# A change to a kernel

A Trainium2 kernel in Tile for eight cores. Each change is traced through the code before it is run; then its result is given, and at the end why.

## The inputs

From the reference program:

~~~python
kernel_name = 'mk_adaln_d1_jaxref_r8_7ec6e3'
~~~

The reference program's inputs, by name, type and shape, before any split over the cores:

~~~text
L0_attn_hidden_states: bfloat16 [4, 1024, 256]
L0_attn_W_qkv: bfloat16 [256, 8192]
L0_attn_W_z: bfloat16 [256, 4096]
L0_attn_W_b: bfloat16 [256, 32]
L0_attn_W_a: bfloat16 [256, 32]
L0_attn_conv_w: bfloat16 [8192, 4]
L0_attn_conv_b: bfloat16 [8192]
L0_attn_dt_bias: bfloat16 [32]
L0_attn_A_log: bfloat16 [32]
L0_attn_norm_gamma: bfloat16 [128]
L0_attn_W_out: bfloat16 [4096, 256]
L0_ffn_w_gate_up: bfloat16 [2048, 256]
L0_ffn_w_down: bfloat16 [256, 1024]
L0_c: bfloat16 [4, 256]
L0_wmod: bfloat16 [256, 1536]
~~~

## The kernel

This version passes the check below. Parts that the changes do not touch are left out, as marked.

~~~python
import concourse.bass as bass
from concourse import mybir
from concourse.libnrt import PhysicalAddress
from concourse.kernels.custom_comms.operand import DstId, remote_transfer
from concourse.kernels.custom_comms.subchip_allgather import NODE, plan
BF = mybir.dt.bfloat16
F32 = mybir.dt.float32
A = mybir.AluOpType
F = mybir.ActivationFunctionType
BIG = 30000.0
NH = 16
NC = 8
def input_shard_spec():
    b = ("core_a", "core_b")
    return {
        "L0_attn_hidden_states": (b, None, None),
        "L0_c": (b, None),
        "L0_attn_W_z": (None, "hbm"),
        "L0_attn_W_b": (None, "hbm"),
        "L0_attn_W_a": (None, "hbm"),
        "L0_attn_W_out": ("hbm", None),
        "L0_attn_dt_bias": ("hbm",),
        "L0_attn_A_log": ("hbm",),
    }
def kernel(tc, ins, outs):
    nc = tc.nc
    V, S, G, T, D = nc.vector, nc.scalar, nc.gpsimd, nc.tensor, nc.sync
# ... lines 28 to 30 left out
    part_d = nc.dram_tensor("part_d", [1024, 256], BF)
    import contextlib
    with contextlib.ExitStack() as es:
        pool = lambda name, bufs=1, **k: es.enter_context(tc.tile_pool(name=name, bufs=bufs, **k))
# ... lines 35 to 38 left out
        PSN = {"x": 3, "b": 2, "y": 2}
        def psum(tag, dt=F32, cols=512):
            return ps.tile([128, cols], dt, name=tag, tag=tag, bufs=PSN[tag])
        nwp = pool("nw")
        I32 = mybir.dt.int32
        def rsqrt(out, x, n, tag="f"):
            t = nwp.tile([128, 32], I32, name="nw_t" + tag, bufs=1)
            u = nwp.tile([128, 32], F32, name="nw_u" + tag, bufs=1)
            V.tensor_scalar(t[:, 0:n], x.bitcast(I32), 1, None, A.logical_shift_right)
            V.tensor_scalar(t[:, 0:n], t[:, 0:n], -1.0, 1597463007.0, A.mult, A.add)
            y = t[:, 0:n].bitcast(F32)
            for it in range(3):
                V.tensor_tensor(u[:, 0:n], y, y, A.mult)
                V.scalar_tensor_tensor(u[:, 0:n], u[:, 0:n], -0.5, x, A.mult, A.mult)
                V.scalar_tensor_tensor(out if it == 2 else y, u[:, 0:n], 1.5, y, A.add, A.mult)
        def weave(*items):
            live = [[g, float(n), 0, bg] for g, n, bg in [(i + (False,))[:3] for i in items]]
            while any(not l[3] for l in live):
                l = min(live, key=lambda l: (l[2] + 1) / l[1])
                try:
                    next(l[0])
                    l[2] += 1
                except StopIteration:
                    live.remove(l)
        def chain(*gens):
            for g in gens:
                yield from g
        ident = cp.tile([128, 128], BF, name="ident")
        ident_f = cp.tile([128, 128], F32, name="ident_f")
        ones_b = cp.tile([128, 128], BF, name="ones_b")
        mask_big = cp.tile([128, 128], BF, name="mask_big")
        cbv = cp.tile([128, 128], BF, name="cbv")
        onehot = lambda c: ident[:, c:c + 1].to_broadcast([128, 128])
        TT = [cp.tile([128, NH, 128], BF, name=f"TT{i}") for i in range(2)]
        WS = [cp.tile([128, NH, 128], BF, name=f"W{i}") for i in range(2)]
        mask16 = cp.tile([128, 4, 16], BF, name="mask16")
        Y0 = [cp.tile([128, 8, 4, 32], BF, name=f"Y0_{i}") for i in range(2)]
        Yd = [cp.tile([128, 576], BF, name=f"Yd_{i}") for i in range(2)]
        Y2d = cp.tile([128, 576], BF, name="Y2d")
        rnP = cp.tile([128, 128], F32, name="rnP")
        rstP = cp.tile([128, 128], F32, name="rstP")
        ssb = ps.tile([128, 512], F32, name="ssb", tag="ss", bufs=1)
        d2s = [dr.tile([2, 64, 32, 32], BF, name=f"d2_{i}") for i in range(2)]
        e_d = [dr.tile([128, NH, 128], BF, name=f"e_d{n}") for n in range(NC)]
        cT = cp.tile([128, 2], BF, name="cT")
        wqk = cp.tile([128, 2, 2048], BF, name="wqk")
        wv = cp.tile([128, 2, 2048], BF, name="wv")
        wz = cp.tile([128, 2, 2048], BF, name="wz")
        wout = cp.tile([128, NH, 256], BF, name="wout")
        cwf = cp.tile([128, 32, 4], F32, name="cwf")
        cbqf = cp.tile([128, 16], F32, name="cbqf")
        hT = cp.tile([128, 2, 1027], BF, name="hT")
        modc = cp.tile([128, 4, 2], F32, name="modc")
        gbB = cp.tile([128, 256], BF, name="gbB")
        gaB = cp.tile([128, 256], F32, name="gaB")
        tails = cp.tile([128, 32, 3], BF, name="tails")
        diag = cp.tile([128, 64, 128], BF, name="diag")
        diagv = cp.tile([128, 64, 128], BF, name="diagv")
        gamC = cp.tile([128, 128], F32, name="gamC")
        dj = cp.tile([128, 128], BF, name="dj")
        neG = cp.tile([128, 128], F32, name="neG")
        rows_d = dr.tile([128, 4, 2, 128], BF, name="rows_d")
        expg_d = dr.tile([128, 128], BF, name="expg_d")
        es2 = es
        stg = es2.enter_context(tc.tile_pool(name="stg", bufs=2))
        QK, VT, AT, PT, RQ, D2, OG, OB = {}, {}, {}, {}, {}, {}, {}, {}
        def proj_raw(w, t, t0, s):
            cp_ = V.tensor_copy if s == 0 and w is wv else S.copy
            dst = stg.tile([128, 2, 259], BF, name="raw", bufs=4)
            pr = psum("y")
# ... lines 109 to 118 left out
        def proj_qk(s, gt=None):
            qk = stg.tile([128, 16, 256], BF, name="qk", bufs=3)
# ... lines 121 to 123 left out
            pnS = stg.tile([128, 2, 16], F32, name="pnS", bufs=1)
            def raw(t):
                raws[t] = proj_raw(wqk, t, 0, s)
                if s == 0:
                    for i in range(8):
                        V.tensor_scalar(diag[:, 4 * t + i, :], ident[:], cwf[:, t + i // 4, i % 4:i % 4 + 1], None, A.mult)
            def conv(t):
                pc = pcs[t] = psum("b" if s == 0 else "y")
                for j in range(2):
                    for i in range(4):
                        T.matmul(pc[:, 256 * j:256 * j + 256], lhsT=diag[:, 4 * (t + j) + i, :], rhs=raws[t][:, j, 3 - i:259 - i], start=(i == 0), stop=(i == 3))
            def act(t):
                for j in range(2):
                    S.activation(qk[:, t + j, :], pcs[t][:, 256 * j:256 * j + 256], F.Silu, bias=cbqf[:, t + j:t + j + 1])
            def norm(t):
                sq = stg.tile([128, 2, 256], BF, name="sqk", bufs=1)
                V.tensor_tensor(sq[:], qk[:, t:t + 2, :], qk[:, t:t + 2, :], A.mult)
                pn = psum("y")
                for cc in range(2):
                    for j in range(2):
                        c0 = cc * 2 + j
                        T.matmul(pn[:, c0:c0 + 1], lhsT=sq[:, j, cc * 128:cc * 128 + 128], rhs=ones_b[:, 0:1], start=True, stop=True)
                V.tensor_copy(pnS[:, :, t:t + 2], pn[:, 0:4].rearrange("p (a b) -> p a b", a=2))
            if s == 0:
                ops = dict(r=raw, c=conv, a=act, n=norm, g=lambda t: next(gt))
                for o in "r0 r2 r4 g g r6 c0 a0 c2 g r8 a2 c4 n0 r10 a4 c6 n2 g r12 a6 c8 n4 r14 a8 c10 n6 a10 c12 n8 a12 c14 n10 a14 n12 n14 g".split():
                    ops[o[0]](int(o[1:] or 0))
                    yield
            else:
                for t in range(0, 24, 2):
                    if t < 16:
# ... lines 155 to 163 left out
            rn0 = stg.tile([128, 2, 16], F32, name="rn0", bufs=1)
            rn1 = stg.tile([128, 2, 16], F32, name="rn1", bufs=1)
            rq = stg.tile([128, 2, 2, 8], F32, name="rq", bufs=3)
            RQ[s] = rq
            pn = pnS
            V.tensor_scalar(rn0[:, :, 0:8], pn[:, :, 0:8], 128.0, 128e-6, A.mult, A.add)
            V.tensor_scalar(rn0[:, :, 8:16], pn[:, :, 8:16], 1e-6, None, A.add)
            rsqrt(rn1[:].rearrange("p a b -> p (a b)"), rn0[:].rearrange("p a b -> p (a b)"), 32, "q")
            V.tensor_copy(rq[:, 0, :, :], rn1[:, :, 0:8])
# ... lines 173 to 177 left out
            rT = stg.tile([128, 128], BF, name="rT", bufs=1)
            V.tensor_copy(rT[:], prt)
            yield
            for cc in range(2):
                for t in range(0, 8, 4):
                    pb = psum("y")
                    for j in range(4):
                        T.matmul(pb[:, j * 128:j * 128 + 128], lhsT=onehot(cc * 8 + t + j), rhs=rT[:], start=True, stop=True)
                    kk = qk[:, 8 + t:12 + t, cc * 128:cc * 128 + 128]
                    V.tensor_tensor(kk, kk, pb[:].rearrange("p (a b) -> p a b", a=4), A.mult)
                    yield
        with tc.tile_pool(name="setup", bufs=1) as sp:
            cbq = sp.tile([128, 16], BF, name="cbq")
            ones_f = sp.tile([128, 128], F32, name="ones_f")
            upper_f = sp.tile([128, 128], F32, name="upper_f")
            upper = sp.tile([128, 128], BF, name="upper")
            mask_t = sp.tile([128, 64], F32, name="mask_t")
            mask_u = sp.tile([128, 64], F32, name="mask_u")
            wab = sp.tile([128, 2, 32], BF, name="wab")
            cwq = sp.tile([128, 32, 4], BF, name="cwq")
            gam = sp.tile([128, 1], BF, name="gam")
            gamf = sp.tile([128, 1], F32, name="gamf")
            dtb = sp.tile([128, NH], BF, name="dtb")
            alb = sp.tile([128, NH], BF, name="alb")
            wmod = sp.tile([128, 2, 1536], BF, name="wmod")
            xt = sp.tile([128, 8, 256], BF, name="xt")
            seta = stg.tile([128, 16, 256], BF, name="qk", bufs=3)[:].rearrange("p a (b c) -> p (a b) c", b=2)
            SETS = [(seta[:, 0:16, :], seta[:, 16:32, :]),
                    tuple(stg.tile([128, NH, 128], BF, name="pP", bufs=4)[:] for _ in range(2))]
            zt = stg.tile([128, NH, 128], BF, name="at", bufs=2)
            G.memset(zt[:], 0.0)
            z_d = dr.tile([128, NH, 128], BF, name="z_d")
            D.dma_start(out=cT[:], in_=c_d[0:1, :].rearrange("o (k p) -> p (o k)", p=128))
            S.dma_start(out=xt[:], in_=x_d[0, :, :].rearrange("(t p) d -> p t d", p=128))
            D.dma_start(out=wmod[:], in_=ins["L0_wmod"][:, :].rearrange("(k p) n -> p k n", p=128))
            for j in range(2):
                D.dma_start(out=wqk[:, :, 1024 * j:1024 * j + 1024],
                            in_=wqkv[:, bass.ds(half * 1024 + 2048 * j, 1024)].rearrange("(k p) n -> p k n", p=128))
                D.dma_start(out=cwq[:, 8 * j:8 * j + 8, :],
                            in_=cw[bass.ds(half * 1024 + 2048 * j, 1024), :].rearrange("(t p) k -> p t k", p=128))
                D.dma_start(out=cbq[:, 8 * j:8 * j + 8],
                            in_=cb[bass.ds(half * 1024 + 2048 * j, 1024)].rearrange("(t p) -> p t", p=128))
            S.dma_start(out=wab[:, :, 0:16], in_=ins["L0_attn_W_a"][:, :].rearrange("(k p) n -> p k n", p=128))
            S.dma_start(out=wab[:, :, 16:32], in_=ins["L0_attn_W_b"][:, :].rearrange("(k p) n -> p k n", p=128))
            S.dma_start(out=dtb[:], in_=ins["L0_attn_dt_bias"][:].unsqueeze(0).to_broadcast([128, NH]))
            S.dma_start(out=alb[:], in_=ins["L0_attn_A_log"][:].unsqueeze(0).to_broadcast([128, NH]))
            S.dma_start(out=gam[:], in_=ins["L0_attn_norm_gamma"][:].unsqueeze(1))
            D.dma_start(out=cwq[:, 16:32, :], in_=cw[bass.ds(half * 2048 + 4096, 2048), :].rearrange("(t p) k -> p t k", p=128))
            D.dma_start(out=wv[:], in_=wqkv[:, bass.ds(half * 2048 + 4096, 2048)].rearrange("(k p) n -> p k n", p=128))
            D.dma_start(out=wout[:], in_=ins["L0_attn_W_out"][:, :].rearrange("(h p) n -> p h n", p=128))
            D.dma_start(out=z_d[:, :, :], in_=zt[:])
            D.dma_start(out=wz[:], in_=ins["L0_attn_W_z"][:, :].rearrange("(k p) n -> p k n", p=128))
            for t in (*TT, *WS):
                D.dma_start(out=t[:], in_=z_d[:, :, :])
            for t in d2s:
                D.dma_start(out=t[:, :, :, :].rearrange("w (a b) c d -> (w a) (b c d)", a=64), in_=zt[:].rearrange("p a b -> p (a b)")[:, 0:1024])
            G.memset(ones_f[:], 1.0)
            G.affine_select(out=ident_f[:], in_=ones_f[:], pattern=[[-1, 128]], compare_op=A.is_equal, fill=0.0, base=0, channel_multiplier=1)
            G.affine_select(out=upper_f[:], in_=ones_f[:], pattern=[[1, 128]], compare_op=A.is_ge, fill=0.0, base=0, channel_multiplier=-1)
            G.affine_select(out=mask_t[:], in_=ones_f[:, 0:64], pattern=[[-32, 4], [0, 16]], compare_op=A.is_ge, fill=0.0, base=-16, channel_multiplier=1)
            G.affine_select(out=mask_u[:], in_=mask_t[:], pattern=[[32, 4], [0, 16]], compare_op=A.is_ge, fill=0.0, base=31, channel_multiplier=-1)
            G.tensor_copy(mask16[:].rearrange("p a b -> p (a b)"), mask_u[:])
            for t in (tails, rnP, rstP, *Y0, *Yd, Y2d):
                G.memset(t[:], 0.0)
            V.tensor_copy(ident[:], ident_f[:])
            V.tensor_copy(upper[:], upper_f[:])
            V.memset(ones_b[:], 1.0)
            V.memset(hT[:, :, 0:3], 0.0)
            V.memset(cbv[:], 0.0)
            D.dma_start(out=cbv[0:16, :], in_=cb[bass.ds(half * 2048 + 4096, 2048)].rearrange("(h c) -> h c", c=128))
            V.tensor_scalar(mask_big[:], upper[:], BIG, -BIG, A.mult, A.add)
            sc = sp.tile([128, 2], BF, name="sc")
            S.activation(sc[:], cT[:], F.Silu)
            eA = sp.tile([128, NH], F32, name="eA")
            S.activation(eA[:], alb[:], F.Exp)
            scb = sp.tile([128, 2, 128], BF, name="scb")
            V.tensor_copy(scb[:], sc[:].unsqueeze(2).to_broadcast([128, 2, 128]))
            st = sp.tile([128, 8, 6], F32, name="st")
            mv = sp.tile([128, 8, 2], F32, name="mv")
            rs = sp.tile([128, 8], F32, name="rs")
            rs0 = sp.tile([128, 8], F32, name="rs0")
            for t in range(8):
                V.bn_stats(st[:, t, :], xt[:, t, :])
                V.bn_aggr(mv[:, t, :], st[:, t, :])
            V.tensor_scalar(rs0[:], mv[:, :, 1], 1e-5, None, A.add)
            rsqrt(rs[:], rs0[:], 8)
            pm = psum("x")
            for m, blk in enumerate((0, 1, 3, 4)):
                for k2 in range(2):
                    col = m * 2 + k2
                    for k in range(2):
                        T.matmul(pm[:, col:col + 1], lhsT=wmod[:, k, blk * 256 + k2 * 128: blk * 256 + k2 * 128 + 128], rhs=sc[:, k:k + 1],
                                 start=(k == 0), stop=(k == 1))
            V.tensor_copy(modc[:].rearrange("p a b -> p (a b)"), pm[:, 0:8])
            V.tensor_scalar(modc[:, 1, :], modc[:, 1, :], 1.0, None, A.add)
            V.tensor_scalar(modc[:, 3, :], modc[:, 3, :], 1.0, None, A.add)
            xn = sp.tile([128, 8, 256], BF, name="xn")
            for g in range(2):
                for t in range(4 * g, 4 * g + 4):
                    V.tensor_scalar(xn[:, t, :], xt[:, t, :], mv[:, t, 0:1], rs[:, t:t + 1], A.subtract, A.mult)
                for k in range(2):
                    pt = psum("x", BF, 1024)
                    for t in range(4):
                        T.transpose(pt[:, t * 128:t * 128 + 128], xn[:, 4 * g + t, k * 128:k * 128 + 128], ident[:])
                    S.activation(hT[:, k, 3 + g * 512:3 + g * 512 + 512], pt[:, 0:512], F.Identity,
                                 scale=modc[:, 1, k:k + 1], bias=modc[:, 0, k:k + 1])
# ... lines 284 to 286 left out
            def gates():
# ... lines 288 to 292 left out
                ab = sp.tile([128, 8, 32], F32, name="ab")
                V.tensor_tensor(ab[:, :, 0:16], pab[:, 0:256].rearrange("p (c n) -> p c n", c=8)[:, :, 0:16],
                                dtb[:].unsqueeze(1).to_broadcast([128, 8, 16]), A.add)
                V.tensor_scalar(ab[:, :, 16:32], pab[:, 0:256].rearrange("p (c n) -> p c n", c=8)[:, :, 16:32], -1.0, None, A.mult)
                yield
                ax = sp.tile([128, 8, 32], F32, name="ax")
# ... lines 299 to 301 left out
                V.scalar_tensor_tensor(ab[:].rearrange("p a b -> p (a b)"), ab[:].rearrange("p a b -> p (a b)"), 0.0,
                                       ax[:].rearrange("p a b -> p (a b)"), A.max, A.add)
                gg = sp.tile([128, 8, NH], F32, name="gg")
                V.tensor_tensor(gg[:], ab[:, :, 0:16], eA[:].unsqueeze(1).to_broadcast([128, 8, NH]), A.mult)
# ... lines 306 to 308 left out
                pG = psum("x")
                T.matmul(pG[:, 0:128], lhsT=upper_f[:], rhs=gg2, start=True, stop=True)
                T.matmul(pG[:, 128:256], lhsT=ones_f[:], rhs=gg2, start=True, stop=True)
                Gt = sp.tile([128, 128], F32, name="Gt")
                Ct = sp.tile([128, 128], F32, name="Ct")
                lb = sp.tile([128, 8, NH], F32, name="lb")
# ... lines 315 to 317 left out
                djf = sp.tile([128, 2, 128], F32, name="djf")
                V.tensor_copy(djf[:, 0, :], pG[:, 128:256])
                V.tensor_tensor(djf[:, 1, :], djf[:, 0, :], Ct[:], A.add)
                pT = psum("x")
                T.transpose(pT[:, 0:128], Gt[:], ident_f[:])
                T.transpose(pT[:, 128:256], Ct[:], ident_f[:])
                gT = sp.tile([128, 128], F32, name="gT")
                V.tensor_copy(gT[:], pT[:, 0:128])
                rows = sp.tile([128, 4, 2, 128], BF, name="rows")
# ... lines 327 to 335 left out
                        T.matmul(pg[:, m * 256:m * 256 + 256], lhsT=scb[:, k, :], rhs=wmod[:, k, blk * 256:blk * 256 + 256],
                                 start=(k == 0), stop=(k == 1))
                g0 = sp.tile([128, 512], F32, name="g0")
                g1 = sp.tile([128, 512], F32, name="g1")
                V.tensor_copy(g0[:], pg[:])
                V.tensor_scalar(g1[:], g0[:], 0.0, 2.0, A.is_ge, A.mult)
                V.scalar_tensor_tensor(g0[:], g0[:], -1.0, g0[:], A.mult, A.max)
                V.tensor_scalar(g0[:], g0[:], 0.25, None, A.max)
                V.scalar_tensor_tensor(g1[:], g1[:], -1.0, g0[:], A.add, A.mult)
                V.tensor_copy(gbB[:], g1[:, 256:512])
                V.tensor_copy(gamf[:], gam[:])
                V.tensor_copy(gaB[:], g1[:, 0:256])
                V.tensor_scalar(gamf[:], gamf[:], 0.5, None, A.mult)
                V.tensor_scalar(wout[:], wout[:], gamf[:], None, A.mult)
                for t in range(16):
                    G.tensor_tensor(diagv[:, 4 * t:4 * t + 4, :], ident[:].unsqueeze(1).to_broadcast([128, 4, 128]),
                                    cwf[:, 16 + t, :].unsqueeze(2).to_broadcast([128, 4, 128]), A.mult)
                yield
                S.activation(gamC[:], djf[:, 0, :], F.Exp)
                S.activation(dj[:], djf[:, 1, :], F.Exp)
                S.activation(neG[:], Gt[:], F.Exp)
                V.tensor_scalar(neG[:], neG[:], -1.0, None, A.mult)
                expg = sp.tile([128, 128], BF, name="expg")
                S.activation(expg[:], gT[:], F.Exp)
                D.dma_start(out=expg_d[:, :], in_=expg[:])
                yield
            with tc.manual_schedule(engines={mybir.EngineType.Activation, mybir.EngineType.PE}):
                weave((proj_qk(0, gates()), 60))
        w1 = es2.enter_context(tc.tile_pool(name="w1", bufs=2))
        So = w1.tile([128, NH, 128], BF, name="Sst", bufs=1)
        EE = {}
        def load_rows(ns):
            for n in ns:
                b = 32 * (n % 4)
                for w in range(2):
                    D.dma_start(out=SETS[n // 4][w][b:b + 4, :, :], in_=rows_d[n * NH:n * NH + NH, :, w, :].rearrange("h r t -> r h t"))
        def decay(ns):
            for n in ns:
                el, er = SETS[n // 4]
                b = slice(32 * (n % 4), 32 * (n % 4) + 4)
                if n < 2:
                    et = EE[n] = w1.tile([128, NH, 128], BF, name="ee", bufs=2)
                for g in range(4):
                    hs = slice(4 * g, 4 * g + 4)
                    pe = psum("x")
                    p4 = pe[:].rearrange("p (a b) -> p a b", a=4)
                    mb = mask_big[:].unsqueeze(1).to_broadcast([128, 4, 128])
                    if n < 2:
                        T.matmul(p4, lhsT=ident[:], rhs=mb, start=True, stop=False)
                    for j in range(4):
                        T.matmul(pe[:, j * 128:j * 128 + 128], lhsT=el[b, 4 * g + j, :], rhs=er[b, 4 * g + j, :], start=(n >= 2), stop=(n >= 2 or j == 3))
                    if n >= 2:
                        V.tensor_tensor(p4, p4, mb, A.add)
                    if n < 2:
                        S.activation(et[:, hs, :].rearrange("p a b -> p (a b)"), pe[:], F.Exp)
                    else:
                        eg = w1.tile([128, 4, 128], BF, name="og", bufs=6)
                        S.activation(eg[:].rearrange("p a b -> p (a b)"), pe[:], F.Exp)
                        G.dma_start(out=e_d[n][:, hs, :], in_=eg[:])
                    yield
        def proj_v(s):
            if s not in VT:
                VT[s] = [stg.tile([128, NH, 128], BF, name="vt", bufs=3) for _ in range(2)]
            vt = VT[s]
            rv = {}
            def conv(q, cc):
                pv = psum("y")
                for j in range(4):
                    r = rv[2 * q + j // 2]
                    T.matmul(pv[:, j * 128:j * 128 + 128], lhsT=onehot(4 * q + j), rhs=cbv[:], start=True, stop=False)
                    for i in range(4):
                        c0 = 3 + cc * 128 - i
                        T.matmul(pv[:, j * 128:j * 128 + 128], lhsT=r[:, j % 2, c0:c0 + 128], rhs=diagv[:, 16 * q + 4 * j + i, :],
                                 start=False, stop=(i == 3))
                S.activation(vt[cc][:, 4 * q:4 * q + 4, :].rearrange("p a b -> p (a b)"), pv[:], F.Silu)
            for q in range(5):
                for u in range(2):
                    if q < 4:
                        rv[2 * q + u] = proj_raw(wv, 4 * q + 2 * u, 16, s)
                        yield
                    if q > 0:
                        conv(q - 1, u)
                        yield
        def prep(n):
            s, cc = n // 2, n % 2
            if n >= 2:
                EE[n] = w1.tile([128, NH, 128], BF, name="ee", bufs=2)
                D.dma_start(out=EE[n][:], in_=e_d[n][:, :, :])
            tk = slice(cc * 128, cc * 128 + 128)
            qk = QK[s]
            at = stg.tile([128, NH, 128], BF, name="at", bufs=2)
            pP = stg.tile([128, NH, 128], BF, name="pP", bufs=4)
            AT[n], PT[n] = at, pP
            ee = EE[n]
            for g in range(4):
                pk = psum("b")
                for w in range(2):
                    for j in range(2):
                        kh = 2 * g + j
                        T.matmul(pk[:, (2 * w + j) * 128:(2 * w + j) * 128 + 128], lhsT=qk[:, 8 + kh, tk], rhs=qk[:, 8 * (1 - w) + kh, tk], start=True, stop=True)
                kks = w1.tile([128, 2, 2, 128], BF, name="kks", bufs=2)
                S.copy(kks[:].rearrange("p a b c -> p (a b c)"), pk[:])
                e4 = ee[:, 4 * g:4 * g + 4, :].rearrange("p (a b) c -> p a b c", b=2)
                for w, dst in ((0, at), (1, pP)):
                    V.tensor_tensor(dst[:, 4 * g:4 * g + 4, :].rearrange("p (a b) c -> p a b c", b=2),
                                    kks[:, w, :, :].unsqueeze(2).to_broadcast([128, 2, 2, 128]), e4, A.mult)
                yield
        def inv(n):
            E = V if n < 2 else G
            d1 = drp.tile([64, 32, 32], BF, name="d1")
            for r in range(4):
                D.dma_start(out=d1[16 * r:16 * r + 16, :, :].rearrange("h j i -> j h i"), in_=AT[n][32 * r:32 * r + 32, :, 32 * r:32 * r + 32])
            a16 = w1.tile([128, 16, 16], BF, name="a16", bufs=2)
            t16 = w1.tile([128, 16, 16], F32, name="t16", bufs=2)
            tmp = w1.tile([128, 16, 16], BF, name="tmp16", bufs=2)
            o16 = w1.tile([128, 2, 16, 16], BF, name="o16", bufs=2)
            for u in range(2):
                us = slice(16 * u, 16 * u + 16)
                D.dma_start(out=a16[64 * u:64 * u + 64, :, :], in_=d1[:, us, us])
            E.memset(t16[:], 0.0)
            E.memset(t16[:].rearrange("p a b -> p (a b)")[:, ::17], 1.0)
            yield
            for j in range(15):
                m = 15 - j
                E.tensor_tensor(tmp[:, :m, :j + 1], a16[:, j, j + 1:].unsqueeze(2).to_broadcast([128, m, j + 1]),
                                t16[:, j:j + 1, :j + 1].to_broadcast([128, m, j + 1]), A.mult)
                E.tensor_tensor(t16[:, j + 1:, :j + 1], t16[:, j + 1:, :j + 1], tmp[:, :m, :j + 1], A.subtract)
                yield
            for w in range(2):
                E.tensor_copy(o16[:, w, :, :], t16[:] if w == 0 else t16[:].rearrange("p a b -> p b a"))
                for u in range(2):
                    us = slice(16 * u, 16 * u + 16)
                    D.dma_start(out=d2s[n % 2][w, :, us, us], in_=o16[64 * u:64 * u + 64, w, :, :])
            yield
        def merge(n):
            tt, at, W, d2 = TT[n % 2], AT[n], WS[n % 2], d2s[n % 2]
            b = [slice(32 * r, 32 * r + 32) for r in range(4)]
            G.memset(W[b[1], :, 0:32], 0.0)
            for w, dst in ((0, W), (1, tt)):
                for r in range(4):
                    (G if w == 1 and n < 2 else D).dma_start(out=dst[b[r], :, b[r]], in_=d2[w, 16 * r:16 * r + 16, :, :].rearrange("h i c -> i h c"))
            yield
            MM = lambda out, lhsT, rhs: T.matmul(out, lhsT=lhsT, rhs=rhs, start=True, stop=True)
            for step in range(6):
                for g8 in range(2):
                    half_step(step, g8, tt, at, W, MM)
                    yield
        def half_step(step, g8, tt, at, W, MM):
# ... lines 484 to 530 left out
            elif step == 4:
                p4 = psum("b")
                v4 = p4[:].rearrange("p (h c) -> p h c", h=8)
                for i, h in enumerate(hd):
                    MM(v4[:, i, :], at[:, h, :], W[:, h, 0:64])
                S.copy(y2v[64:128, :, :], v4[64:128, :, :])
            else:
                p5 = psum("b")
                v5 = p5[:].rearrange("p (h c) -> p h c", h=8)
# ... lines 540 to 542 left out
        def seq(n):
            s, cc = n // 2, n % 2
            tk = slice(cc * 128, cc * 128 + 128)
            tt, qk, vt, pP = TT[cc], QK[s], VT[s][cc], PT[n]
            ogs = OG[n] = {}
            ktok = w1.tile([128, 8, 128], BF, name="ktok", bufs=1)
            if n < NC - 1:
                pt = psum("x", BF, 1024)
                for kh in range(8):
                    T.transpose(pt[:, kh * 128:kh * 128 + 128], qk[:, 8 + kh, tk], ident[:])
                S.copy(ktok[:].rearrange("p a b -> p (a b)"), pt[:])
            bbs, qgs, kds, rrs, uus, tzs = {}, {}, {}, {}, {}, {}
            def st0(q):
                kv = slice(2 * q, 2 * q + 2)
                if n < NC - 1:
                    kd = w1.tile([128, 4, 128], BF, name="kd", bufs=2)
# ... lines 559 to 564 left out
                if q % 2 == 0:
                    bbs[q // 2] = w1.tile([128, 8, 128], BF, name="bb", bufs=2)
                    D.dma_start(out=bbs[q // 2][:], in_=expg_d[n * NH + 4 * q:n * NH + 4 * q + 8, :].unsqueeze(0).to_broadcast([128, 8, 128]))
                b4 = bbs[q // 2][:, 4 * (q % 2):4 * (q % 2) + 4, :].rearrange("p (a b) c -> p a b c", b=2)
                qg = qgs[q] = w1.tile([128, 4, 128], BF, name="qg", bufs=2)
                V.tensor_tensor(qg[:].rearrange("p (a b) c -> p a b c", b=2),
                                qk[:, 2 * q:2 * q + 2, tk].unsqueeze(2).to_broadcast([128, 2, 2, 128]), b4, A.mult)
            def st1(q):
                if n == 0:
                    return
                p1 = psum("x")
                for j in range(4):
                    T.matmul(p1[:, j * 128:j * 128 + 128], lhsT=qk[:, 8 + 2 * q + j // 2, tk], rhs=So[:, 4 * q + j, :], start=True, stop=True)
                rr = rrs[q] = w1.tile([128, 4, 128], BF, name="rr", bufs=2)
                for j in range(4):
                    h = 4 * q + j
                    V.scalar_tensor_tensor(rr[:, j, :], p1[:, j * 128:j * 128 + 128], neG[:, n * NH + h:n * NH + h + 1], vt[:, h, :], A.mult, A.add)
            def stz(q):
                pz = psum("x")
                for j in range(4):
                    h = 4 * q + j
                    for k in range(2):
                        T.matmul(pz[:, j * 128:j * 128 + 128], lhsT=wz[:, k, h * 128:h * 128 + 128],
                                 rhs=hT[:, k, 3 + n * 128:3 + n * 128 + 128], start=(k == 0), stop=(k == 1))
                tz = tzs[q] = w1.tile([128, 4, 128], BF, name="tz", bufs=1)
                S.activation(tz[:].rearrange("p a b -> p (a b)"), pz[:], F.Tanh, scale=0.5)
            def st2(q):
                p2 = psum("x")
                for j in range(4):
                    T.matmul(p2[:, j * 128:j * 128 + 128], lhsT=tt[:, 4 * q + j, :],
                             rhs=rrs[q][:, j, :] if n > 0 else vt[:, 4 * q + j, :], start=True, stop=True)
                uu = uus[q] = w1.tile([128, 4, 128], BF, name="uu", bufs=2)
                S.copy(uu[:].rearrange("p a b -> p (a b)"), p2[:])
            def st3(q):
                hs = slice(4 * q, 4 * q + 4)
                uu = uus[q]
                p4 = psum("x")
                for j in range(4):
                    h = 4 * q + j
                    if n > 0:
                        T.matmul(p4[:, j * 128:j * 128 + 128], lhsT=So[:, h, :], rhs=qgs[q][:, j, :], start=True, stop=False)
                    T.matmul(p4[:, j * 128:j * 128 + 128], lhsT=uu[:, j, :], rhs=pP[:, h, :], start=(n == 0), stop=True)
                sq = w1.tile([128, 4, 128], BF, name="osq", bufs=1)
                S.activation(sq[:].rearrange("p a b -> p (a b)"), p4[:], F.Square)
                og = ogs[q] = w1.tile([128, 4, 128], BF, name="og", bufs=6)
                V.scalar_tensor_tensor(og[:].rearrange("p a b -> p (a b)"), tzs[q][:].rearrange("p a b -> p (a b)"), 1.0, p4[:], A.add, A.mult)
                if n < NC - 1:
                    p3 = psum("x")
                    for j in range(4):
                        T.matmul(p3[:, j * 128:j * 128 + 128], lhsT=kds[q][:, j, :], rhs=uu[:, j, :], start=True, stop=True)
                    if n > 0:
                        for j in range(4):
                            h = 4 * q + j
                            V.scalar_tensor_tensor(So[:, h, :], So[:, h, :], gamC[:, n * NH + h:n * NH + h + 1], p3[:, j * 128:j * 128 + 128], A.mult, A.add)
                    else:
                        V.tensor_copy(So[:, hs, :].rearrange("p a b -> p (a b)"), p3[:])
                return sq
            def st4(q, sq):
                for j in range(4):
                    c0 = (n % 2) * 16 + 4 * q + j
                    T.matmul(ssb[:, c0:c0 + 1], lhsT=sq[:, j, :], rhs=ones_b[:, 0:1], start=True, stop=True)
            st0(0)
            yield
# ... lines 628 to 643 left out
        def fin(n):
            rq, og = RQ[n // 2], OG[n]
            cc = n % 2
            rst0 = w1.tile([128, 8, 2], F32, name="rst0", bufs=1)
            c0 = cc * 16
            V.tensor_tensor(rst0[:], ssb[:, c0:c0 + 16].rearrange("p (a b) -> p a b", b=2), rq[:, 1, cc, :].unsqueeze(2).to_broadcast([128, 8, 2]), A.mult)
            r2 = rst0[:].rearrange("p a b -> p (a b)")
            V.tensor_scalar(r2, r2, 1.0 / 128, 1e-6, A.mult, A.add)
            rst1 = w1.tile([128, 8, 2], F32, name="rst1", bufs=1)
            rsqrt(rst1[:].rearrange("p a b -> p (a b)"), r2, 16)
# ... lines 654 to 657 left out
            rT = w1.tile([128, 128], BF, name="rT", bufs=1)
            V.tensor_copy(rT[:], prt)
            d3 = drp.tile([16, 128], BF, name="d3")
# ... lines 661 to 663 left out
            rb = w1.tile([128, NH, 128], BF, name="ee", bufs=2)
# ... lines 665 to 671 left out
            ob = w1.tile([128, 256], BF, name="ob", bufs=1)
# ... lines 673 to 687 left out
        wguT = wqk
        def ffn_weights():
            D.dma_start(out=wnat, in_=ins["L0_ffn_w_gate_up"][:, :].rearrange("(t p) d -> p t d", p=128))
            D.dma_start(out=wdn, in_=ins["L0_ffn_w_down"][:, :].rearrange("(k p) n -> p k n", p=128))
            yield
            for i in range(0, 16, 4):
                pt = psum("y", BF, 1024)
                for k in range(2):
                    for j in range(4):
                        T.transpose(pt[:, (4 * k + j) * 128:(4 * k + j) * 128 + 128], wnat[:, i + j, k * 128:k * 128 + 128], ident[:])
                S.copy(wguT[:, :, i * 128:i * 128 + 512], pt[:].rearrange("p (k n) -> p k n", k=2))
                yield
            for i in range(0, 8, 4):
                pt = psum("y", BF, 1024)
                for j in range(4):
                    for k in range(2):
                        T.transpose(pt[:, (2 * j + k) * 128:(2 * j + k) * 128 + 128], wdn[:, k, (i + j) * 128:(i + j) * 128 + 128], ident[:])
                V.tensor_tensor(wdT[:, i:i + 4, :], pt[:].rearrange("p (i d) -> p i d", i=4), gbB[:].unsqueeze(1).to_broadcast([128, 4, 256]), A.mult)
                yield
        chip = [list(range(8))]
        same = plan(2, 0) == plan(2, 1)
        def exchange(dst, pairs):
            with tc.collective(replica_groups=chip, shared_outs=[dst], sems=2) as cc:
                passed = cc.remote_sem_update_broadcast(cc.sems[1]).ins
                for arm in tc.SwitchCoreId([mybir.EngineType.Pool], n=NODE if same else 4 * NODE):
                    me = plan(2, arm.node_id_4 & 1)[arm.pa.phys]
                    to = me.writes[1 - me.rank]
                    pa = PhysicalAddress.from_phys(to.dst)
                    for d, src in pairs:
                        cc.remote_dma_fused([remote_transfer(dst_ids=[DstId(rid=pa.rid, pnc=pa.pnc)], dma_engine_mask=to.engines,
                                                             remote_sem=cc.sems[0].sem, src=src(me.rank), dst=d)])
                cc.wait_inc(cc.sems[0], 8 * len(pairs), acquire=[dst])
                cc.wait_inc(cc.sems[1], passed.remote_sem_inc(), acquire=[dst])
        def ffn(i0, ni, recv):
            N = 128 * ni
            if ni == 3:
                for i in range(3):
                    D.dma_start(out=own[:, i, :], in_=part_d[bass.ds(half * 128 + i * 256, 128), :])
            else:
                for c in range(2):
                    D.dma_start(out=own[64 * c:64 * c + 64, 3, :], in_=part_d[bass.ds(half * 64 + 768 + 128 * c, 64), :])
            st = w1.tile([128, 3, 6], F32, name="st2", bufs=1)
            mv = w1.tile([128, 3, 2], F32, name="mv2", bufs=1)
            rs = w1.tile([128, 3], F32, name="rs2", bufs=1)
            rs0 = w1.tile([128, 3], F32, name="rs02", bufs=1)
            for i in range(ni):
                V.tensor_tensor(x1[:, i0 + i, :], xh[:, i0 + i, :], own[:, i0 + i, :], A.add)
            for i in range(ni):
                V.tensor_tensor(x1[:, i0 + i, :], x1[:, i0 + i, :], recv[:, i, :], A.add)
                V.bn_stats(st[:, i, :], x1[:, i0 + i, :])
                V.bn_aggr(mv[:, i, :], st[:, i, :])
            yield
            V.tensor_scalar(rs0[:, 0:ni], mv[:, 0:ni, 1], 1e-5, None, A.add)
            rsqrt(rs[:, 0:ni], rs0[:, 0:ni], ni)
            for i in range(ni):
                V.tensor_scalar(xn2[:, i0 + i, :], x1[:, i0 + i, :], mv[:, i, 0:1], rs[:, i:i + 1], A.subtract, A.mult)
            yield
            for k in range(2):
                pt = psum("b", BF, 1024)
                for i in range(ni):
                    T.transpose(pt[:, i * 128:i * 128 + 128], xn2[:, i0 + i, k * 128:k * 128 + 128], ident[:])
                V.tensor_scalar(h2T[:, k, i0 * 128:i0 * 128 + N], pt[:, 0:N], modc[:, 3, k:k + 1], modc[:, 2, k:k + 1], A.mult, A.add)
            yield
            hv = hh[:, i0 * 1024:i0 * 1024 + 8 * N].rearrange("p (i n) -> p i n", i=8)
            step = 2 if ni == 1 else 1
            for i in range(0, 8, step):
                pgu = [psum("y"), psum("y")]
                for u in range(2):
                    for j in range(step):
                        c0 = u * 1024 + (i + j) * 128
                        for k in range(2):
                            T.matmul(pgu[u][:, j * N:j * N + N], lhsT=wguT[:, k, c0:c0 + 128], rhs=h2T[:, k, i0 * 128:i0 * 128 + N], start=(k == 0), stop=(k == 1))
                sg = sgs[:, (i // step) % 2, 0:step * N]
                S.activation(sg, pgu[0][:, 0:step * N], F.Silu)
                V.tensor_tensor(hv[:, i:i + step, :].rearrange("p a b -> p (a b)"), sg, pgu[1][:, 0:step * N], A.mult)
                yield
            for i in range(ni):
                pf = psum("b")
                for j in range(8):
                    T.matmul(pf[:, 0:256], lhsT=hv[:, j, i * 128:i * 128 + 128], rhs=wdT[:, j, :], start=(j == 0), stop=(j == 7))
                V.tensor_tensor(xn2[:, i0 + i, :], x1[:, i0 + i, :], pf[:, 0:256], A.add)
                yield
        def gather(dst, src, i0, ni):
            with tc.collective(replica_groups=chip, shared_outs=[dst], sems=1) as cc:
                inc = cc.remote_dma_broadcast_einops(dst, src, remote_sem=cc.sems[0], repeat="R p f -> S p R f")
                cc.wait_inc(cc.sems[0], inc, acquire=[dst])
            for r in range(8):
                q = D if r % 2 else S
                if ni == 3:
                    o = outs[0][r // 2, :, :].rearrange("(i h p) d -> h p i d", h=2, p=128)[r % 2, :, 0:3, :]
                    q.dma_start(out=o, in_=dst[:, r, :].rearrange("p (i d) -> p i d", i=3))
            if ni == 1:
                for h in range(2):
                    for c in range(2):
                        t0 = 768 + 128 * c + 64 * h
                        (D if c else S).dma_start(out=outs[0][:, t0:t0 + 64, :].rearrange("b p d -> p b d"), in_=dst[64 * c:64 * c + 64, h:8:2, :])
        R1 = view(diagv, 54, 60).rearrange("p (i d) -> p i d", i=3)
        R2 = view(diagv, 60, 62).rearrange("p (i d) -> p i d", i=1)
        def hp(g, off=1200):
            while True:
                with tc.high_priority(offset=off):
                    try:
                        next(g)
                    except StopIteration:
                        return
                yield
        EN = mybir.EngineType
        with tc.manual_schedule(engines={EN.Activation, EN.PE}):
            load_rows(range(4))
            load_rows(range(4, 8))
            weave((hp(decay((0, 1))), 8))
            pv0 = proj_v(0)
            for _ in range(3):
                next(pv0)
            weave((hp(prep(0)), 4))
            i0 = hp(inv(0))
            next(i0)
            weave((hp(prep(1)), 4))
            i1 = hp(inv(1))
            next(i1)
            weave((chain(i0, i1), 30), (chain(pv0, proj_qk(1)), 44))
            weave((decay(range(2, 8)), 24))
        weave((hp(merge(0)), 13))
        Cs = [proj_qk(2), proj_v(1), proj_qk(3), proj_v(2), ffn_weights(), proj_v(3)]
        pv = part_d[:, :].rearrange("(i h p) d -> h p i d", h=2, p=128)
        for n in range(NC):
            sq = hp(seq(n), 2500)
            items = [(sq, 18)]
            if n < NC - 1:
                items.append((hp(merge(n + 1)), 13))
            if n < NC - 2:
                items += [(hp(chain(prep(n + 2), inv(n + 2))), 30), (Cs[n], 30)]
            if n == 6:
                for i in range(3):
                    D.dma_start(out=xh[:, i, :], in_=x_d[0, bass.ds(half * 128 + i * 256, 128), :])
                for c in range(2):
                    D.dma_start(out=xh[64 * c:64 * c + 64, 3, :], in_=x_d[0, bass.ds(half * 64 + 768 + 128 * c, 64), :])
                weave((fin(5), 10), *[i + (True,) for i in items])
                exchange(R1, [(R1, lambda rank: pv[1 - rank, :, 0:3, :])])
                f1 = ffn(0, 3, R1)
                weave(*items, (f1, 40, True))
            elif n == 7:
                weave(*items, (fin(6), 10), (f1, 18))
            else:
                weave(*items, *([(fin(n - 1), 10)] if n else []))
        g1 = view(diag, 0, 48).rearrange("p (r f) -> p r f", r=8)
        gather(g1, view(diagv, 24, 30), 0, 3)
        weave((fin(7), 1))
        hf = lambda rank: slice(64 - 64 * rank, 128 - 64 * rank)
        exchange(R2, [(R2[0:64, 0, :], lambda rank: part_d[832 - 64 * rank:896 - 64 * rank, :]),
                      (R2[64:128, 0, :], lambda rank: part_d[960 - 64 * rank:1024 - 64 * rank, :])])
        weave((ffn(3, 1, R2), 1))
        g2 = wz[:, 0, :].rearrange("p (r f) -> p r f", r=8)
        gather(g2, view(diagv, 30, 32), 3, 1)
~~~

## The check

Each version is built for the chip and then run in the instruction-level simulator with its race detector on. The run must end, and the outputs must be finite and agree with the reference within bounds. A version can fail by a data race, a semaphore race, a deadlock, NaN or inf, wrong values, a read of memory that it has not written, or a refusal by the build. The simulator fills memory that was never written with NaN and refuses most reads of bytes that still belong to an earlier tile. Tile gives a tile its slot at its first write; tiles of one tag take their slots in the order in which the code first writes them, while other ready work may be reordered; a deadlock over slots is found when the kernel is built.

## Change 1, to the kernel above

~~~diff
--- before.py
+++ after.py
@@ -227,10 +227,6 @@
             D.dma_start(out=wout[:], in_=ins["L0_attn_W_out"][:, :].rearrange("(h p) n -> p h n", p=128))
             D.dma_start(out=z_d[:, :, :], in_=zt[:])
             D.dma_start(out=wz[:], in_=ins["L0_attn_W_z"][:, :].rearrange("(k p) n -> p k n", p=128))
-            for t in (*TT, *WS):
-                D.dma_start(out=t[:], in_=z_d[:, :, :])
-            for t in d2s:
-                D.dma_start(out=t[:, :, :, :].rearrange("w (a b) c d -> (w a) (b c d)", a=64), in_=zt[:].rearrange("p a b -> p (a b)")[:, 0:1024])
             G.memset(ones_f[:], 1.0)
             G.affine_select(out=ident_f[:], in_=ones_f[:], pattern=[[-1, 128]], compare_op=A.is_equal, fill=0.0, base=0, channel_multiplier=1)
             G.affine_select(out=upper_f[:], in_=ones_f[:], pattern=[[1, 128]], compare_op=A.is_ge, fill=0.0, base=0, channel_multiplier=-1)
@@ -380,12 +376,9 @@
                     pe = psum("x")
                     p4 = pe[:].rearrange("p (a b) -> p a b", a=4)
                     mb = mask_big[:].unsqueeze(1).to_broadcast([128, 4, 128])
-                    if n < 2:
-                        T.matmul(p4, lhsT=ident[:], rhs=mb, start=True, stop=False)
                     for j in range(4):
-                        T.matmul(pe[:, j * 128:j * 128 + 128], lhsT=el[b, 4 * g + j, :], rhs=er[b, 4 * g + j, :], start=(n >= 2), stop=(n >= 2 or j == 3))
-                    if n >= 2:
-                        V.tensor_tensor(p4, p4, mb, A.add)
+                        T.matmul(pe[:, j * 128:j * 128 + 128], lhsT=el[b, 4 * g + j, :], rhs=er[b, 4 * g + j, :], start=True, stop=True)
+                    V.tensor_tensor(p4, p4, mb, A.add)
                     if n < 2:
                         S.activation(et[:, hs, :].rearrange("p a b -> p (a b)"), pe[:], F.Exp)
                     else:
@@ -793,21 +786,28 @@
                 yield
         EN = mybir.EngineType
         with tc.manual_schedule(engines={EN.Activation, EN.PE}):
-            load_rows(range(4))
-            load_rows(range(4, 8))
+            load_rows(range(2))
+            for t in (*TT, *WS):
+                D.dma_start(out=t[:], in_=z_d[:, :, :])
+            for t in d2s:
+                D.dma_start(out=t[:, :, :, :].rearrange("w (a b) c d -> (w a) (b c d)", a=64), in_=zt[:].rearrange("p a b -> p (a b)")[:, 0:1024])
+            load_rows(range(2, 8))
             weave((hp(decay((0, 1))), 8))
+            weave((hp(prep(0)), 4))
             pv0 = proj_v(0)
             for _ in range(3):
                 next(pv0)
-            weave((hp(prep(0)), 4))
             i0 = hp(inv(0))
             next(i0)
             weave((hp(prep(1)), 4))
             i1 = hp(inv(1))
             next(i1)
             weave((chain(i0, i1), 30), (chain(pv0, proj_qk(1)), 44))
-            weave((decay(range(2, 8)), 24))
+            dk = decay(range(2, 8))
+            next(dk)
         weave((hp(merge(0)), 13))
+        for _ in dk:
+            pass
         Cs = [proj_qk(2), proj_v(1), proj_qk(3), proj_v(2), ffn_weights(), proj_v(3)]
         pv = part_d[:, :].rearrange("(i h p) d -> h p i d", h=2, p=128)
         for n in range(NC):
~~~

### Trace

1. The hunks in order.
 - Setup: six D DMAs go away there. Four read `z_d` into `TT[0..1]` and `WS[0..1]`; two read `zt` (pool `stg`, tag `at`, bufs=2) into `d2s[0..1]`.
 - `decay`: for n<2 the identity matmul that put `mask_big` into the bank is dropped, the four matmuls become start/stop True, and the VectorE add of `mb` now runs for every n. PSUM tag `x` (3 slots).
 - Main block: `load_rows(range(4))` and `load_rows(range(4, 8))` become `range(2)`, the six zero DMAs, then `range(2, 8)`.
 - `prep(0)` moves ahead of the three `next(pv0)` calls. Tags `b`, `kks`, `at`, `pP` against `y`, `raw`.
 - `decay(range(2, 8))`: one group stays under `manual_schedule`; the other 23 are emitted after `merge(0)` and outside that block. Tags `x`, `og`; DRAM `e_d`.

2. Do the moved DMAs still have live sources? `zt` and `z_d` are bound inside `with tc.tile_pool(name="setup")`, but `zt` comes from `stg.tile(..., name="at", bufs=2)` and `z_d` from `dr`. Both pools outlive `sp`. The Python names stay in the function's scope. The writers remain in setup: `G.memset(zt[:], 0.0)` and `D.dma_start(out=z_d[:, :, :], in_=zt[:])`. Sources are therefore written and not in recycled `setup` space.

3. Could something touch the destinations before their zeros? The first other write to `d2s[0]` is at the end of `inv(0)`: `D.dma_start(out=d2s[n % 2][w, :, us, us], ...)`. `next(i0)` emits only the `d1` and `a16` DMAs and two memsets, and comes after the zero block in code. The rest of `i0` runs in the weave, later again. `W` is first written in `merge(0)` by `G.memset(W[b[1], :, 0:32], 0.0)`, and `tt` in the same generator. Each zero write is traced before its overwrite, so the write-after-write edge keeps the same direction as before. Completion is covered by Tile's semaphores, not by the queue; the Trainium skill's DMA page says two DMAs through one engine are unordered without a completion wait. No edge is lost, since the tiles are the same tracked tiles.

4. Does the longer life of `zt` block tag `at`? First writes in code: `zt` (slot 0), `AT[0]` in `prep(0)` (slot 1), `AT[1]` in `prep(1)` (needs a release). `zt` is released after the `z_d` store and the two `d2s` zero DMAs. Those are traced before `prep(0)` and need only `zt`, whose memset is in setup. They may sit on the D queue behind `load_rows(range(2))`, which waits for `rows_d`, produced by `gates` (partly left out) before this block. Nothing there waits for `AT[1]`. `AT[2]` then waits for `AT[0]`, whose last readers are in `inv(0)` and `merge(0)`, as before. There is no cycle.

5. `load_rows` trips: n=0 gives b=0, n=1 b=32; later n=2 b=64, n=3 b=96, then n=4..7 repeat in `SETS[1]`. All 8 values are still loaded once, into both w. `decay(0)` reads partitions 0..3 and `decay(1)` 32..35, loaded by the first call. `decay(2)` onward reads what the second call writes. First-write order on `qk` remains `QK[0]`, `seta`, `QK[1]`: three slots. On `pP` it remains `SETS[1]` twice, `PT[0]`, `PT[1]`: four slots.

6. Is the new mask path legal and correct for n<2? Trip n=0, g=0: four matmuls each fill 128 fp32 columns of one 512-column bank, each with start=True. The skill's PSUM page states that a `first_mm` clears bits over the bank, not data, so the second matmul leaves columns 0..127 as they stand; no column is accumulated twice. Then `V.tensor_tensor(p4, p4, mb, A.add)` has one PSUM input, one SBUF bf16 input and a 4-byte PSUM output. The page's limit is at most one tensor input from PSUM, and its narrow-write rule is met by fp32. `mb` is `upper*30000 - 30000`, so 0 where kept and -30000 where masked; `Exp` then gives the same factors with the sum taken in another order. The last group, n=1 g=3, is the same with b=32 and `el[b, 12+j, :]`.

7. Could the added VectorE instruction race in the bank? PE writes `pe`, V reads and writes it, ScalarE reads it in `S.activation(et[:, hs, :]..., pe[:], F.Exp)`. All name one tile, so Tile orders PE to V to ACT, and the slot goes to a new tile only after ACT. With 3 slots, groups 0..2 fill them and group 3 waits for group 0's Exp. PE and ACT are held in code order, and code order puts that Exp before group 3's matmul; V waits only on PE. This closes without a cycle.

8. `prep(0)` before `pv0`: its inputs are `QK[0]` from `proj_qk(0)` and `EE[0]` from `decay((0, 1))`, both traced earlier. It takes tag `b` (2) and `kks` (2), each consumed within the group. The three `next(pv0)` calls then run raw for q=0 u=0, q=0 u=1, and q=1 u=0, holding three of four `raw` slots, before the same following weave as before. `prep(1)` takes no `raw` or `y`. The interleaving of `pv0` with `proj_qk(1)` keeps its order, so the `raw` and `y` sequence is unchanged.

9. The split `decay` generator. `next(dk)` emits n=2, g=0 completely, including `G.dma_start(out=e_d[n][:, hs, :], in_=eg[:])`, and stops at `yield` with no context manager open. After `merge(0)` the loop emits g=1..3 of n=2 and four groups each for n=3..7: 3+20=23. Locals `el`, `er`, `b` survive in the generator. All six matrices get all 16 heads.

10. Can the late groups meet a reader or a slot owner too early? `prep(2)` reads `e_d[2]` in the n=0 weave, after `for _ in dk`. `proj_qk(2)` takes a `qk` slot there too; `seta`'s last readers, groups of n=2,3, are already traced. `PT[2]` similarly follows the `SETS[1]` readers. Tag `og`: 24 `eg` tiles rotate through 6 slots, each freed by its G DMA, before `seq(0)`'s `og`. Tag `x`: `seq(0)` with `hp(..., 2500)` has higher priority, but its first writes follow the decay tiles' order, and those decay groups depend on nothing in `seq(0)`.

11. `merge(0)` now precedes those groups. Lines of `half_step` are left out, so its full list of PSUM tags is not visible; the printed steps use `b`. Its inputs `AT[0]`, `WS[0]`, `TT[0]`, `d2s[0]` do not depend on decay n≥2. Conversely the decay groups need `SETS`, `mask_big` and slots only. Running code order one instruction at a time frees every visible slot, which gives an acyclic order.

12. Weighing. No printed line loses a writer, reverses a dependency or needs an extra slot. Space does not grow: no tile is added. The riskiest new access is `d2s` zeroing from `zt` late in life, next to `AT[1]` taking the slot; it is closed by `zt` being in `stg` and by the DMAs being traced before `prep(0)`. The second is the in-place PSUM add for n<2, closed by step 6. The forecast is a pass, with residual doubt in the scheduler's handling of the unmanaged decay groups beside `merge(0)`.

Verdict before the run: it passes the check (chance of passing: 88 in 100).

### Result

The version passed the check.

## Why change 1 passed

A near version produced NaN or inf:

~~~text
concourse.bass_interp.WorkerFailure: Worker process crashed during simulation: 1 (exit code 1), 2 (exit code 1), 3 (exit code 1), 4 (exit code 1), 5 (exit code 1), 6 (exit code 1), 7 (exit code 1), 8 (exit code 1)
Worker 1 raised bass_rust.NonfiniteError: e_d2_131 has 196608 nan elements, 75%
(The other workers' errors are in this exception's `raised`, and on stderr.)
~~~

From that version to this one:

~~~diff
--- before.py
+++ after.py
@@ -804,6 +804,10 @@
             next(i1)
             weave((chain(i0, i1), 30), (chain(pv0, proj_qk(1)), 44))
+            dk = decay(range(2, 8))
+            next(dk)
         weave((hp(merge(0)), 13))
-        Cs = [chain(decay(range(2, 8)), proj_qk(2)), proj_v(1), proj_qk(3), proj_v(2), ffn_weights(), proj_v(3)]
+        for _ in dk:
+            pass
+        Cs = [proj_qk(2), proj_v(1), proj_qk(3), proj_v(2), ffn_weights(), proj_v(3)]
         pv = part_d[:, :].rearrange("(i h p) d -> h p i d", h=2, p=128)
         for n in range(NC):
@@ -813,5 +817,5 @@
                 items.append((hp(merge(n + 1)), 13))
             if n < NC - 2:
-                items += [(hp(chain(prep(n + 2), inv(n + 2))), 30), (Cs[n], 30 if n else 54)]
+                items += [(hp(chain(prep(n + 2), inv(n + 2))), 30), (Cs[n], 30)]
             if n == 6:
                 for i in range(3):
~~~

The weakest place is the hand-over through DRAM. `decay` writes `e_d[2]` in four pieces, one per `g`, with `G.dma_start(out=e_d[n][:, hs, :], in_=eg[:])`, and the first step of `prep(2)` reads all 16 heads with `D.dma_start(out=EE[n][:], in_=e_d[n][:, :, :])`. Tile takes dependencies from code order, so every piece must be emitted before that read. Here `next(dk)` and `for _ in dk: pass` emit all 24 groups before the loop that builds `prep(2)`.

The near version put `decay(range(2, 8))` into `Cs[0]`, in one weave with `prep(2)`. By the key `(l[2] + 1) / l[1]`, `Cs[0]` goes first at 1/54, then `prep(2)` at 1/30, ahead of the second decay group at 2/54. Only heads 0..3 were written. The read thus covered 12 unwritten heads: 128 × 12 × 128 = 196608 elements of 262144, which is the message's "e_d2_131 has 196608 nan elements, 75%". The deciding rule, that a read depends only on writes emitted before it, comes from the code order and Tile's tracking; the message's count confirms it. The weight change back to 30 alone would not help: at 1/30 each, the tie goes to `prep(2)`, listed first (not run).

On a chip. No chip run of this version is shown, and a pass in the simulator leaves that open.

The trace in hindsight. The forecast was right. Step 10 decided it: "`prep(2)` reads `e_d[2]` in the n=0 weave, after `for _ in dk`", with step 9's recount of 3+20=23 later groups behind the one emitted by `next(dk)`. Step 12 named the `d2s` zeroing as the riskiest access, although the near run failed at the `e_d[2]` read that step 10 had closed. Step 11 rested on `half_step`, most of which is left out, for the tags of `merge(0)`. The pass settles that doubt and step 12's doubt about decay groups outside `manual_schedule`, for this build and simulator only."}

To carry over. When a generator that fills a DRAM buffer piece by piece is moved into or out of a weave, run the weave's keys by hand and check that every piece is emitted before the generator that reads the whole buffer takes its first step.
